# A change to a kernel

A Trainium2 kernel in raw Bass. Each change is traced through the code before it is run; then its result is given, and at the end why.

## The inputs

From the reference program:

~~~python
kernel_name = 'mk_prb_d1_jaxref_r4_1b933d'
~~~

The reference program's inputs, by name, type and shape:

~~~text
L0_attn_x: float32 [8, 1024, 256]
L0_attn_w_qkv: float32 [256, 768]
L0_attn_b_qkv: float32 [768]
L0_attn_w_out: float32 [256, 256]
L0_attn_b_out: float32 [256]
L0_ffn_W_Q: float32 [256, 256]
L0_ffn_W_K: float32 [256, 256]
L0_ffn_W_O: float32 [256, 256]
L0_ffn_W_inv: float32 [256, 256]
L0_ffn_V_fwd: float32 [8, 256, 64]
L0_ffn_W_fwd: float32 [8, 256, 64]
L0_ffn_U_fwd: float32 [8, 256, 64]
L0_ffn_b_fwd: float32 [8, 256]
L0_ffn_V_inv: float32 [8, 256, 64]
L0_ffn_W_inv_exp: float32 [8, 256, 64]
L0_ffn_U_inv: float32 [8, 256, 64]
L0_ffn_b_inv: float32 [8, 256]
L0_ffn_router_w1: float32 [256, 256]
L0_ffn_router_b1: float32 [256]
L0_ffn_router_w2: float32 [8, 256]
L0_ffn_router_b2: float32 [8]
L0_ffn_alpha_bi: float32 []
L0_ffn_expert_bias: float32 [8]
~~~

## The kernel

This version passes the check below. Parts that the changes do not touch are left out, as marked.

~~~python
from contextlib import ExitStack
from concourse import mybir
F32 = mybir.dt.float32
F32R = mybir.dt.float32r
BF16 = mybir.dt.bfloat16
I32 = mybir.dt.int32
ALU = mybir.AluOpType
ACT = mybir.ActivationFunctionType
AX_X = mybir.AxisListType.X
P = 128
WINDOW = 64
N_GLOBAL = 4
LN_EPS = 1e-5
MASKED = -1e30
LOWEST = -3e38
RSQRT_START = 0x5F3759DF
class Seq:
    def __init__(self, engine, steps=None):
        self.e, self.steps, self.n, self.met = engine, steps, 0, {}
    def wait_ge(self, sem, count):
        if count > self.met.get(id(sem), 0):
            self.met[id(sem)] = count
            self.e.wait_ge(sem, count)
    def step(self, ins):
        ins.then_inc(self.steps)
        self.n += 1
    def wait_step(self):
        self.wait_ge(self.steps, self.n)
class Plan:
    def __init__(self):
        self.stages, self.count, self.place, self.turn, self.slot = [], {}, {}, {}, {}
    def add(self, kind, *key, uses=()):
        self.stages.append((kind, *key))
        self.count[kind] = self.count.get(kind, 0) + 1
        self.place[(kind, *key)] = self.count[kind]
        for what in uses:
            self.turn[what] = self.turn.get(what, 0) + 1
            self.slot[(kind, *key), what] = self.turn[what]
    def nth(self, kind, *key):
        return self.place.get((kind, *key), 0)
    def use(self, what, kind, *key):
        return self.slot[(kind, *key), what]
# ... lines 43 to 45 left out
):
    NB, S, D = x.shape
    KE, _, R = V_fwd.shape
    HD = 16
    NH = D // HD
    NG = N_GLOBAL
    NL = NH - NG
    KR = KE * R
    DB = D // P
    KB = KR // P
    C = 512
    NC = S // C
    T = C // P
    ST = S // P
    CHUNKS = NB * NC
    SCALE = float(HD) ** -0.5
    BW = P + WINDOW
    HALF = C // 2
# ... lines 64 to 69 left out
    G16 = 6 * HD
    KSTK = G16 + 3
    RIGHT = (0, 1, 2, 0, 1, 0)
    STACK = ((slice(0, 3 * HD), None), (slice(3 * HD, 4 * HD), (0, 1)), (slice(4 * HD, 5 * HD), (1, 2)), (slice(5 * HD, 6 * HD), (0, 2)))
    VW = HD + 1
    def tiles(c):
# ... lines 76 to 82 stand in the diff
    def exp_use():
        turns["exp"] += 1
        return f"he{turns['exp'] % 4}"
    def fold_use():
        turns["fold"] += 1
        return f"bank{(turns['fold'] - 1) % 8}"
    where = {}
# ... lines 90 to 141 stand in the diff
    add("bias_parts")
    add("settle")
    add("keep", 0)
    add("stacks", 0, "local")
    add("stacks", 0, "global")
    add("bias_in")
# ... lines 148 to 323 stand in the diff
            return ctx.enter_context(nc.sbuf_tensor(name, shape, dt))
        def sem(name):
            return ctx.enter_context(nc.semaphore(name))
# ... lines 327 to 332 left out
        bias_rows = sb("bias_rows", [KSTK, D], BF16)
        spread = sb("spread", [KSTK, 2 * KB, P], BF16)
# ... lines 335 to 344 stand in the diff
        l_bias = sb("l_bias", [P, 2])
        inv_n = sb("inv_n", [P, ST])
        QS_W = NH * C // 2
# ... lines 348 to 356 left out
        QS = carve(QS_W).bitcast(BF16).rearrange("p (h t) -> p h t", h=NH)
# ... lines 358 to 364 stand in the diff
        CH = sb("CH", [P, DB, C], F32R)
        CL = sb("CL", [P, DB, C], F32R)
        rest = sb("rest", [P, 2, C])
        carry = sb("carry", [P, DB])
        stats = sb("stats", [P, T, 6])
        mv = sb("mv", [P, T, 2])
        var = sb("var", [P, 4, T])
# ... lines 372 to 381 left out
        PH = sb("PH", [P, 2, C], F32R)
        PL = sb("PL", [P, 2, C], F32R)
# ... lines 384 to 390 stand in the diff
        ctok = sb("ctok", [P, T, D])
        cinv = sb("cinv", [P, 2, T, 4])
        logit_f = craw[:, 0, :]
        PS = ctx.enter_context(nc.psum_tensor("PS", [P, 8, 512], F32))
        parts_d = nc.dram_tensor("parts_d", (2, D, 3, C), BF16, kind="Internal").ap()
        peak_d = [nc.dram_tensor(f"peak_d_{n}", (3 * k, C), BF16, kind="Internal").ap() for n, k in (("local", NL), ("global", NG))]
        xr = x.rearrange("n (c t p) d -> n c p t d", c=NC, t=T)
        outr = out.rearrange("n (c t p) d -> n c p t d", c=NC, t=T)
# ... lines 399 to 401 left out
        rWQ, rWK, rWI, rWO, rR1, tWI, tR1, rOUT = (raw((DB, D)) for _ in range(8))
        rQKV = prod[:, :, :].rearrange("p a b -> p (a b)").rearrange("p (b d) -> p b d", b=DB)
# ... lines 404 to 410 stand in the diff
        borow = HE[0:1, 2, 256:256 + D]
# ... lines 412 to 424 left out
        FOLDS = ((rWQ, rV[0], COL_X, KR), (rWK, rV[2], COL_C, KR), (rWQ, tR1, COL_R, D), (gQ, tR1, COL_R + D, D),
                 (gQ, rV[1], COL_X + KR, KR), (gK, rV[3], COL_C + KR, KR))
        bank_read = [sem(f"bank{i}_read_out") for i in range(8)]
# ... lines 428 to 435 stand in the diff
        peak_out = [sem(f"peak_out{i}") for i in range(2)]
        peak_in = [sem(f"peak_in{i}") for i in range(2)]
        raw_in = [sem(f"raw_in{i}") for i in range(5)]
        tok_done, turned, xhi, xlo, carried, chi, clo = (sem(n) for n in ("tok_done", "turned", "xhi", "xlo", "carried", "chi", "clo"))
        parts_ps, part1, part3, local_in, global_in, kept = (sem(n) for n in ("parts_ps", "part1", "part3", "local_in", "global_in", "kept"))
# ... lines 441 to 443 left out
        lpeaks_ps, gpeaks_ps, lscores_ps, gscores_ps, ctx_turned, ctx_hi, out_ps = (
            sem(n) for n in ("lpeaks_ps", "gpeaks_ps", "lscores_ps", "gscores_ps", "ctx_turned", "ctx_hi", "out_ps"))
        dve_step, pool_step, blank, cleared, selected, readied = (sem(n) for n in ("dve_step", "pool_step", "blank", "cleared", "selected", "readied"))
        columns_ps, biases_in, split_hi, split_lo, turned_w, fold_ps = (sem(n) for n in ("columns_ps", "biases_in", "split_hi", "split_lo", "turned_w", "fold_ps"))
        fold_hi, out_hi, out_lo, bparts_in, bias_in = (sem(n) for n in ("fold_hi", "out_hi", "out_lo", "bparts_in", "bias_in"))
        def psum(i, rows=P, lo=0, hi=512):
            return PS[0:rows, i, lo:hi]
# ... lines 451 to 464 left out
        def out_of_bank(*stage):
            i = bank_of(*stage)
            return bank_read[i], use(f"bank{i}", *stage)
        def last_local(ch):
# ... lines 469 to 474 stand in the diff
        def weight_pairs(wcol, src_h, src_l):
# ... lines 476 to 480 left out
        def tensor_program(e):
# ... lines 482 to 487 left out
            def take(i, *stage):
                q.wait_ge(bank_read[i], use(f"bank{i}", *stage) - 1)
            for stage in plan.stages:
# ... lines 491 to 510 left out
                elif kind == "values":
# ... lines 512 to 516 left out
                    for a in range(2):
# ... lines 518 to 523 left out
                        ins = mms(psum(i, lo=a * D, hi=(a + 1) * D), pairs)
# ... lines 525 to 544 stand in the diff
                elif kind == "weight_rows":
# ... lines 546 to 584 left out
                elif kind == "mix":
# ... lines 586 to 593 left out
                    for t in range(T):
                        for u in (UL, UH)[part:] if part else (UH, UL):
                            ins = e.matmul(out_half(t), (PH, PL)[part][:, h, t * P:(t + 1) * P], u[:, j, :], start=False, stop=False,
                                           skip_group_check=True)
# ... lines 598 to 621 stand in the diff
                    q.wait_ge(peak_split[which], ch + 1)
                    take(4, *stage)
                    ps = PS[0:3 * n, 4, :].bitcast(BF16)
# ... lines 625 to 680 left out
                elif kind == "gav":
# ... lines 682 to 689 left out
                    for g in range(4):
                        ins = e.matmul(PS[32 * g:32 * g + VW, 4, half * HALF + lo:(half + 1) * HALF], Va[:, j, g, :],
                                       HE[:, slots[g // 2], HALF * (g % 2) + lo:HALF * (g % 2 + 1)],
                                       start=(j == 0 and half == 0), stop=last, skip_group_check=True)
                        if g % 2 == 1:
# ... lines 695 to 701 stand in the diff
                        ins = e.transpose(psum(tb, lo=t * P, hi=(t + 1) * P), craw[:, r, t * P:(t + 1) * P], ident[:, :])
# ... lines 703 to 717 stand in the diff
                                ins = e.matmul(out_half(t), a[:, k, t * P:(t + 1) * P], b[:, k, :], start=False,
                                               stop=(k == DB - 1 and a is PL), skip_group_check=True)
# ... lines 720 to 771 left out
        def scalar_program(e):
            q = Seq(e)
            for stage in plan.stages:
# ... lines 775 to 791 left out
                elif kind == "values":
                    ch, u = key
                    i = 2 + u
# ... lines 795 to 808 stand in the diff
                    q.wait_ge(he_read[j], use(f"he{j}", *stage) - 1)
                    e.activation(HE[:, j, :], psum(i), ACT.Gelu, bias=r_bias[:, j % DB:j % DB + 1]).then_inc(bank_read[i])
# ... lines 811 to 873 left out
                elif kind == "cin":
                    ch, grp = key
                    r, cb = grp % 2, 7 if grp else 4
# ... lines 877 to 879 left out
                    q.wait_ge(craw_read[r], use(f"craw{r}", "cout", ch, grp) - 1)
                    e.activation(craw[:, r, :], psum(cb), ACT.Copy).then_inc(bank_read[cb])
                elif kind == "cparts":
# ... lines 883 to 889 stand in the diff
                    q.wait_ge(raw_in[0], 16 * N_RAW[0])
                    e.activation(columns[:, 0:7 * KE], PS[:, i, 0:7 * KE], ACT.Copy).then_inc(bank_read[i])
                    q.wait_ge(bank_read[i], use(f"bank{i}", *stage))
# ... lines 893 to 919 left out
                elif kind == "fold_u":
# ... lines 921 to 923 left out
                    if w:
                        q.wait_ge(*out_of_bank("alpha"))
                        e.activation(UH[:, key[0], :], PS[:, i, 0:D], ACT.Identity, scale=alphac).then_inc(fold_hi)
                    else:
# ... lines 928 to 953 stand in the diff
                        q.wait_step()
# ... lines 955 to 963 left out
                    elif piece == "correct":
                        q.step(e.tensor_scalar(a2, a1, -0.5, 1.5, ALU.mult, ALU.add))
# ... lines 966 to 974 stand in the diff
                    i, c = 2 + k, ch % NC
# ... lines 976 to 1004 left out
                elif kind == "keep":
# ... lines 1006 to 1012 left out
                    if ch % NC == 0:
                        e.memset(KL[0:KSTK, :, 0:WINDOW], 0.0).then_inc(kept)
# ... lines 1015 to 1054 stand in the diff
                    q.wait_step()
# ... lines 1056 to 1097 left out
                elif kind == "product":
# ... lines 1099 to 1103 left out
                    q.wait_ge(bank_read[4], use("bank4", *stage))
                    q.wait_ge(c_ps, nth(*stage))
# ... lines 1106 to 1112 stand in the diff
                        q.wait_ge(fold_ps, len(products))
# ... lines 1114 to 1116 left out
                    e.tensor_tensor(ctok[:, :, grp * 64:(grp + 1) * 64].rearrange("p t (g d) -> p t g d", g=4), raw_t[:, :, :, 0:HD],
                                    cinv[:, r, :, :].unsqueeze(3).to_broadcast([P, T, 4, HD]), ALU.mult).then_inc(bank_read[tb])
# ... lines 1119 to 1128 stand in the diff
                        else:
                            q.wait_ge(phl_read[1], use("phl1", *stage))
# ... lines 1131 to 1136 stand in the diff
                    q.wait_ge(selected, N_SELECT)
# ... lines 1138 to 1200 left out
        def gpsimd_program(e):
            q = Seq(e, pool_step)
            def select(view, pattern, base, cm, op=ALU.is_ge, fill=MASKED, after=0):
                q.wait_ge(selected, after)
                e.affine_select(out=view, in_=view, compare_op=op, fill=fill, base=base, pattern=pattern, channel_multiplier=cm).then_inc(selected)
            for stage in plan.stages:
                kind, key = stage[0], stage[1:]
                if kind == "boot":
# ... lines 1209 to 1222 stand in the diff
                    e.iota(positions[:, :], pattern=[[P, ST]], base=1, channel_multiplier=1).then_inc(selected)
# ... lines 1224 to 1244 left out
        def sync_program(e):
            q = Seq(e)
            def load(dst, src, group):
                e.dma_start(dst, src).then_inc(raw_in[group], 16)
# ... lines 1249 to 1255 stand in the diff
                    load(rows8[:, 0:D], router_w2, 0)
# ... lines 1257 to 1271 left out
                    for dst, src in zip(rU, (U_fwd, U_inv)):
                        for b in range(DB):
# ... lines 1274 to 1283 stand in the diff
                    q.wait_ge(part3, nth("parts", ch, w, DB - 1))
                    q.wait_ge(local_in, 128 * ch)
# ... lines 1286 to 1327 left out
                elif kind == "rows":
                    ch, which = key
                    lo, n = ((NG, NL), (0, NG))[which]
# ... lines 1331 to 1334 left out
                    q.wait_ge(peak_out[which], 16 * (ch + 1))
                    e.dma_start(QS[G16:KSTK, lo:lo + n, :], peak_d[which].rearrange("(a h) t -> a h t", h=n)).then_inc(peak_in[which], 16)
# ... lines 1337 to 1345 stand in the diff
            block.vector(vector_program)
# ... lines 1347 to 1352 left out
def kernel(**inputs):
# ... lines 1354 to 1359 left out
    for name in _INS:
# ... lines 1361 to 1364 left out
        args.append(nc.dram_tensor(f"in_{name}_dram", a.shape, _mybir.dt.from_np(a.dtype), kind="ExternalInput").ap())
    shape = tuple(inputs['L0_attn_x'].shape)
    args.append(nc.dram_tensor("out_0_dram", shape, _mybir.dt.float32, kind="ExternalOutput").ap())
# ... lines 1368 to 1371 left out
~~~

## The check

Each version is built for the chip and then run in the instruction-level simulator with its race detector on. The run must end, and the outputs must be finite and agree with the reference within bounds. A version can fail by a data race, a semaphore race, a deadlock, NaN or inf, wrong values, a read of memory that it has not written, or a refusal by the build. The simulator fills memory that was never written with NaN and refuses most reads of bytes that still belong to an earlier tile.

## Change 1, to the kernel above

~~~diff
--- before.py
+++ after.py
@@ -76,7 +76,7 @@
         return [(j, half) for j in range((c + 1) * T) for half in range(2) if (half + 1) * HALF > (j - c * T) * P]
     plan = Plan()
     add, nth, use = plan.add, plan.nth, plan.use
-    turns = {"score": 0, "exp": 0, "fold": 0}
+    turns = {"score": 0, "exp": 0, "fold": 0, "peak": 0}
     def score_use():
         turns["score"] += 1
         return f"bank{5 + turns['score'] % 2}"
@@ -90,52 +90,126 @@
     def add_on(kind, *key, uses):
         add(kind, *key, uses=uses)
         where[(kind, *key)] = [int(u[-1]) for u in uses]
-    local_pairs = [(t, pair) for t in range(T) for pair in range(NL // 2)]
-    EARLY = 10
-    FILLS = 47
-    FIRST_LOCAL = 3
-    LAST_LOCALS = 2
-    def add_lpeak(ch, t, pair):
-        add_on("lpeak", ch, t, pair, uses=[score_use()])
-    def add_gpeak(ch, t, g):
-        for q in range(ch % NC + 1):
-            add_on("gpeak", ch, t, g, q, uses=[score_use()])
-    def add_turn(ch):
-        for k in range(DB):
-            add("turn", ch, k, uses=[f"bank{2 + k}"])
-    def add_parts(ch):
-        for w in (1, 0):
-            for b in range(DB):
-                add("parts", ch, w, b, uses=[f"bank{2 + b}"])
+    def peak_use():
+        turns["peak"] += 1
+        return f"bank{(5, 6, 7)[turns['peak'] % 3]}"
+    NORM = ("moments", "start", "square", "correct", "square", "correct", "square", "correct", "scale")
+    def add_lpeak(ch, t, grp):
+        add_on("lpeak", ch, t, grp, uses=[peak_use()])
+    def add_gpeak(ch, t, j):
+        add_on("gpeak", ch, t, j, uses=[peak_use()])
+    def add_turn(ch, k):
+        add("turn", ch, k, uses=[f"bank{2 + k}"])
+    def add_parts(ch, w, b):
+        add("parts", ch, w, b, uses=[f"bank{2 + b}"])
+        if b == DB - 1:
             add("parts_out", ch, w)
-    def add_values(ch):
-        for u in range(T // 2):
-            add("values", ch, u, uses=[f"bank{2 + u}"])
-        add("vshift", ch)
+    def add_values(ch, u):
+        add("values", ch, u, uses=[f"bank{2 + u}"])
+        if u == T // 2 - 1:
+            add("vshift", ch)
     def add_hidden(ch, j):
-        add("hidden", ch, j, uses=[f"bank{(4, 7)[j % 2]}", f"he{j}"])
-    NORM = ("moments", "start", "square", "correct", "square", "correct", "square", "correct", "scale")
-    def add_norm(ch, i):
-        add("norm", ch, i)
+        add("hidden", ch, j, uses=[f"bank{2 + j % 2}", f"he{j}"])
+    def add_cout(ch, grp):
+        add("cout", ch, grp, uses=["bank4", f"craw{grp % 2}"])
+    def add_x(ch, j, part):
+        add("x", ch, j, part, uses=["bank2"] if part == 0 else [])
+    def add_c(ch, j, part):
+        add("c", ch, j, part, uses=["bank3"] if part == 0 else [])
+    def add_mix(ch, j, part):
+        add("mix", ch, j, part, uses=[f"phl{j % 2}"] if part else [])
+    def add_lscore(ch, grp, half, pair):
+        add_on("lscore", ch, grp, half, pair, uses=[score_use(), exp_use()])
+    def add_lav(ch, grp, half):
+        add("lav", ch, grp, half, uses=["bank7"] if half == 0 else [])
+        where["lav", ch, grp, half] = [where["lscore", ch, grp, half, pair][1] for pair in range(2)]
+        if half == 1:
+            add("cin", ch, grp)
+    def add_gscore(ch, j, half, pair):
+        add_on("gscore", ch, j, half, pair, uses=[score_use(), exp_use()])
+    def add_gav(ch, j, half):
+        add("gav", ch, j, half, uses=["bank4"] if (j, half) == (0, 0) else [])
+        where["gav", ch, j, half] = [where["gscore", ch, j, half, pair][1] for pair in range(2)]
+        if (j, half) == tiles(ch % NC)[-1]:
+            add("cin", ch, 0)
+    def weave(main, side):
+        done = 0
+        for n, (stage, *key) in enumerate(main):
+            stage(*key)
+            upto = len(side) * (n + 1) // len(main)
+            for other, *other_key in side[done:upto]:
+                other(*other_key)
+            done = upto
+    def local_stages(ch):
+        groups = [(grp, half) for grp in range(1, 1 + NL // 4) for half in range(2)]
+        order = []
+        for n, (grp, half) in enumerate(groups):
+            order += [(add_lscore, ch, grp, half, pair) for pair in range(2)]
+            if n:
+                order.append((add_lav, ch, *groups[n - 1]))
+                if groups[n - 1][1] == 0 and n > 1:
+                    order.append((add_cout, ch, groups[n - 1][0] - 1))
+        return order, [(add_lav, ch, *groups[-1]), (add_cout, ch, groups[-1][0])]
+    def global_stages(ch):
+        order = []
+        tl = tiles(ch % NC)
+        for n, (j, half) in enumerate(tl):
+            order += [(add_gscore, ch, j, half, pair) for pair in range(2)]
+            if n:
+                order.append((add_gav, ch, *tl[n - 1]))
+        return order, [(add_gav, ch, *tl[-1])]
+    def expert_stages(ch):
+        order = []
+        for j in range(2 * KB):
+            if j < 2 * KB - 1:
+                order += [(add_x, ch, j + 1, 0), (add_x, ch, j + 1, 1)]
+            if j:
+                order += [(add_c, ch, j, 0), (add_c, ch, j, 1)]
+            order.append((add_product, ch, j))
+            if j:
+                order += [(add_mix, ch, j - 1, 0), (add_mix, ch, j - 1, 1)]
+        return order
+    def add_product(ch, j):
+        add("product", ch, j, uses=["bank4"])
+    def add_gates(ch):
+        add("gates", ch, uses=["bank7"])
+        add("gate_parts", ch)
+    def peak_stages(ch):
+        c = ch % NC
+        order = [(add_lpeak, ch, t, grp) for t in range(T) for grp in range(NL // 4)] + [(add, "found", ch, 0), (add_rows, ch, 0)]
+        order += [(add_gpeak, ch, t, j) for t in range(T) for j in range(c * T + t + 1)] + [(add, "found", ch, 1)]
+        if ch + 1 < CHUNKS:
+            at_ = len(order) // 3
+            step = (len(order) - at_) // len(NORM)
+            for n in range(len(NORM)):
+                order.insert(at_ + n * (step + 1), (add, "norm", ch + 1, n))
+        return order
+    def add_rows(ch, which):
+        add("rows", ch, which, uses=["bank4"])
     add("boot")
-    for i in range(len(NORM)):
-        add_norm(0, i)
-    add_turn(0)
+    for n in range(len(NORM)):
+        add("norm", 0, n)
+    for k in range(DB):
+        add_turn(0, k)
+    add("load", 1)
     add("consts", uses=["bank4", "bank7"])
     add_on("columns", uses=[fold_use()])
     add("split_qkv")
-    add_parts(0)
-    add_values(0)
+    for w in (1, 0):
+        for b in range(DB):
+            add_parts(0, w, b)
+    for u in range(T // 2):
+        add_values(0, u)
     add_on("alpha", uses=[fold_use()])
-    for i in range(3):
+    for n in range(3):
         for b in range(DB):
-            add_on("turn_w", i, b, uses=[fold_use()])
-    for i in range(2):
+            add_on("turn_w", n, b, uses=[fold_use()])
+    for n in range(2):
         for f in range(DB):
-            add_on("join", i, f, uses=[fold_use()])
-    for i in range(6):
+            add_on("join", n, f, uses=[fold_use()])
+    for n in range(6):
         for d in range(DB):
-            add_on("fold", i, d, uses=[fold_use()])
+            add_on("fold", n, d, uses=[fold_use()])
     add("split_out")
     for w in range(3):
         add_on("bias_row", w, uses=[fold_use()])
@@ -148,176 +222,63 @@
     for j in range(2 * DB):
         add_hidden(0, j)
     add("logits", 0, uses=["bank7", "craw0"])
-    early = list(local_pairs[:EARLY])
-    for i in range(2 * KB):
-        add_on("fold_u", i, uses=[fold_use()])
-        if i >= 3:
-            for t, pair in early[:2]:
-                add_lpeak(0, t, pair)
-            del early[:2]
-    for t, pair in early:
-        add_lpeak(0, t, pair)
+    for n in range(2 * KB):
+        add_on("fold_u", n, uses=[fold_use()])
+    add("residual", 0)
+    add("gates", 0, uses=["bank7"])
+    add("gate_parts", 0)
+    for part in range(2):
+        add_x(0, 0, part)
+    for part in range(2):
+        add_c(0, 0, part)
+    add("weight_rows", 0, uses=["bank7"])
+    add("open", 0, uses=["bank0", "bank1"])
     for ch in range(CHUNKS):
-        c = ch % NC
         nxt = ch + 1 < CHUNKS
+        weave(expert_stages(ch), peak_stages(ch))
+        order, rest_of = local_stages(ch)
+        side = [(add_mix, ch, 7, 0), (add_mix, ch, 7, 1), (add_rows, ch, 1)]
         if nxt:
-            add("load", ch + 1)
-        late = []
-        waiting = []
-        def flush(keep):
-            while waiting:
-                grp = waiting.pop(0)
-                tb = 4 if grp in (1, 2) else 2 + grp % 2
-                add("cout", ch, grp, uses=[f"bank{tb}", f"craw{grp % 2}"])
-            while len(late) > keep:
-                unit = late.pop(0)
-                if unit[0] == "lav":
-                    _, grp, half, slots = unit
-                    add("lav", ch, grp, half, uses=["bank7"] if half == 0 else [])
-                    where["lav", ch, grp, half] = [int(u[-1]) for u in slots]
-                    if half == 1:
-                        add("cin", ch, grp)
-                        waiting.append(grp)
-                else:
-                    _, j, half, slots, closes = unit
-                    add("gav", ch, j, half, uses=["bank4"] if (j, half) == (0, 0) else [])
-                    where["gav", ch, j, half] = [int(u[-1]) for u in slots]
-                    if closes:
-                        add("cin", ch, 0)
-                        waiting.append(0)
-        def local_unit(grp, half, i, slots):
-            if i < 2:
-                he = exp_use()
-                slots.append(he)
-                add_on("lscore", ch, grp, half, i, uses=[score_use(), he])
-            else:
-                late.append(("lav", grp, half, slots))
-                flush(1)
-        side = [("lpeak", t, pair) for t, pair in local_pairs[EARLY:]] + [("found", 0)]
-        locals_ = []
-        for grp in range(1, 1 + NL // 4):
-            for half in range(2):
-                slots = []
-                locals_ += [("local", grp, half, i, slots) for i in range(3)]
-        norm = list(range(len(NORM))) if nxt else []
-        gl = [(t, g) for t in range(T) for g in range(NG)]
-        for k, (t, g) in enumerate(gl):
-            side.append(("gpeak", t, g))
-            if k == 0:
-                side.append(("rows", 0))
-            if k >= FIRST_LOCAL:
-                take = max(1, (len(locals_) - LAST_LOCALS) // (len(gl) - k))
-                side += locals_[:take]
-                del locals_[:take]
-            if k >= 2 and norm:
-                side.append(("with", side.pop(), norm.pop(0)))
-        side += locals_[:-LAST_LOCALS]
-        del locals_[:-LAST_LOCALS]
-        gone = [0, 0]
-        def unit_in(unit):
-            if unit[0] == "with":
-                unit_in(unit[1])
-                add_norm(ch + 1, unit[2])
-            elif unit[0] == "lpeak":
-                add_lpeak(ch, *unit[1:])
-            elif unit[0] == "gpeak":
-                add_gpeak(ch, *unit[1:])
-            elif unit[0] == "found":
-                add("found", ch, unit[1])
-            elif unit[0] == "rows":
-                add("rows", ch, unit[1], uses=["bank4"])
-            else:
-                local_unit(*unit[1:])
-        def fill():
-            gone[0] += 1
-            upto = min(len(side), len(side) * gone[0] // FILLS)
-            for unit in side[gone[1]:upto]:
-                unit_in(unit)
-            gone[1] = upto
-        def add_x(j, midway=None):
-            add("x", ch, j, 0, uses=["bank2"])
-            if midway:
-                midway()
-            add("x", ch, j, 1)
-        def add_c(j):
-            add("c", ch, j, 0, uses=["bank3"])
-            fill()
-            add("c", ch, j, 1)
-        add_x(0)
-        add("gates", ch, uses=["bank7"])
-        fill()
-        add_c(0)
-        add("gate_parts", ch)
-        fill()
-        for j in range(8):
-            if j < 7:
-                add_x(j + 1, fill)
-                fill()
-            if j:
-                add_c(j)
-            else:
-                add("weight_rows", ch, uses=["bank7"])
-            fill()
-            add("product", ch, j, uses=["bank4"])
-            if j:
-                add("mix", ch, j - 1, 0)
-                fill()
-                add("mix", ch, j - 1, 1, uses=[f"phl{(j - 1) % 2}"])
-            else:
-                add("open", ch, uses=["bank0", "bank1"])
-            fill()
-        assert gone[1] == len(side) and not norm
-        add("found", ch, 1)
+            side = [(add_turn, ch + 1, 0)] + side[:2] + [(add_turn, ch + 1, 1), side[2]]
+            side += [(add_parts, ch + 1, w, b) for w in (1, 0) for b in range(DB)]
+            if ch + 2 < CHUNKS:
+                side.append((add, "load", ch + 2))
+        weave(order, side)
         if nxt:
-            add_turn(ch + 1)
-        for unit in locals_:
-            local_unit(*unit[1:])
-        add("mix", ch, 7, 0)
-        add("mix", ch, 7, 1, uses=["phl1"])
-        add("rows", ch, 1, uses=["bank4"])
+            add("keep", ch + 1)
+            add("stacks", ch + 1, "local")
+            add_hidden(ch + 1, 0)
+        add_lav(*rest_of[0][1:])
         if nxt:
-            add_parts(ch + 1)
-        tl = tiles(c)
-        for k, (j, half) in enumerate(tl):
-            slots = []
-            for pair in range(2):
-                slots.append(exp_use())
-                add_on("gscore", ch, j, half, pair, uses=[score_use(), slots[-1]])
-            late.append(("gav", j, half, slots, (j, half) == tl[-1]))
-            flush(1)
-            if k == 0 and nxt:
-                add("keep", ch + 1)
-                add("stacks", ch + 1, "local")
+            add_hidden(ch + 1, 1)
+        add_cout(*rest_of[1][1:])
+        if nxt:
+            add_hidden(ch + 1, 2)
+            add_hidden(ch + 1, 3)
+            add("logits", ch + 1, uses=["bank7", "craw0"])
+        order, rest_of = global_stages(ch)
+        weave(order, [(add_gates, ch + 1)] if nxt else [])
         if nxt:
             add("stacks", ch + 1, "global")
-        flush(0)
-        early = list(local_pairs[:EARLY]) if nxt else []
-        def early_peaks(n):
-            for t, pair in early[:n]:
-                add_lpeak(ch + 1, t, pair)
-            del early[:n]
+            add_values(ch + 1, 0)
+        for stage, *key in rest_of:
+            stage(*key)
         if nxt:
-            add_values(ch + 1)
-        flush(0)
+            add_values(ch + 1, 1)
+            add("weight_rows", ch + 1, uses=["bank7"])
+        add_cout(ch, 0)
         if nxt:
-            add_hidden(ch + 1, 0)
-        early_peaks(2)
+            for part in range(2):
+                add_x(ch + 1, 0, part)
+        for k in range(DB):
+            add_on("cparts", ch, k, uses=[score_use()])
         if nxt:
-            add_hidden(ch + 1, 1)
-        early_peaks(1)
-        for k in range(DB):
-            add("cparts", ch, k, uses=[f"bank{2 + k}"])
+            for part in range(2):
+                add_c(ch + 1, 0, part)
+        add("finish", ch, uses=["phl0", "phl1"])
         if nxt:
-            add_hidden(ch + 1, 2)
-        early_peaks(2)
-        if nxt:
-            add_hidden(ch + 1, 3)
-        early_peaks(2)
-        add("finish", ch, uses=["phl0", "phl1"])
-        early_peaks(1)
-        if nxt:
-            add("logits", ch + 1, uses=["bank7", "craw0"])
-        early_peaks(len(early))
+            add("residual", ch + 1)
+            add("open", ch + 1, uses=["bank0", "bank1"])
     ctx = ExitStack()
     with ctx:
         def sb(name, shape, dt=F32):
@@ -335,10 +296,10 @@
         W2 = sb("W2", [P, DB, KE])
         ident = sb("ident", [P, P])
         ident_b = sb("ident_b", [P, P], BF16)
-        band = sb("band", [P, 2, BW])
-        strip = sb("strip", [P, C])
         mask_l = sb("mask_l", [P, WINDOW], BF16)
         mask_g = sb("mask_g", [P, P], BF16)
+        peak_mask_l = sb("peak_mask_l", [P, 2, P], BF16)
+        peak_mask_g = sb("peak_mask_g", [P, P], BF16)
         q_bias = sb("q_bias", [P, DB])
         k_bias = sb("k_bias", [P, DB])
         r_bias = sb("r_bias", [P, DB])
@@ -358,7 +319,7 @@
         KL = carve(KL_W).bitcast(BF16).rearrange("p (h t) -> p h t", h=NL)
         KG = carve(KG_W).bitcast(BF16).rearrange("p (h t) -> p h t", h=NG)
         parts = carve(PT_W).bitcast(BF16).rearrange("p (w i b t) -> p w i b t", w=2, i=3, b=DB)
-        xt = [sb(f"xt{i}", [P, T, D]) for i in range(2)]
+        xt = sb("xt", [P, T, D])
         tok = sb("tok", [P, T, D])
         XH = sb("XH", [P, DB, C], F32R)
         XL = sb("XL", [P, DB, C], F32R)
@@ -384,7 +345,7 @@
         positions = sb("positions", [P, ST], I32)
         peak = sb("peak", [P, T, NH])
         peak_rest = sb("peak_rest", [P, T, NH])
-        peak_part = sb("peak_part", [P, T, NG])
+        block_peak = [sb(f"block_peak{c}", [P, T, NG, (c + 1) * T]) for c in range(NC)]
         peak_t = [sb(f"peak_t_{n}", [P, T, 3 * k], BF16) for n, k in (("local", NL), ("global", NG))]
         peak_f = sb("peak_f", [3 * NL, C], BF16)
         craw = sb("craw", [P, 2, C])
@@ -404,7 +365,7 @@
         tWO = craw[:, 1, :].rearrange("p (b d) -> p b d", b=DB)
         gQ, gK = rWI, rR1
         rV = [raw((DB, KR)) for _ in range(4)]
-        rU = [t_[:, :, :].rearrange("p t d -> p (t d)").rearrange("p (b k) -> p b k", b=DB) for t_ in (xt[1], ctok)]
+        rU = [t_[:, :, :].rearrange("p t d -> p (t d)").rearrange("p (b k) -> p b k", b=DB) for t_ in (xt, ctok)]
         rows8 = HE[0:KE, 0, :]
         rows8b = HE[0:KE, 1, :]
         columns = HE[:, 2, 0:64]
@@ -428,8 +389,7 @@
         he_read = [sem(f"he{i}_read") for i in range(4)]
         craw_read = [sem(f"craw{i}_read") for i in range(2)]
         phl_read = [sem(f"split{i}_read") for i in range(2)]
-        x_in = [sem(f"x_in{i}") for i in range(2)]
-        stored = [sem(f"stored{i}") for i in range(2)]
+        x_in, residual_in, stored = (sem(n) for n in ("x_in", "residual_in", "stored"))
         parts_out = [sem(f"parts_out{i}") for i in range(2)]
         peak_split = [sem(f"peak_split{i}") for i in range(2)]
         peak_turned = [sem(f"peak_turned{i}") for i in range(2)]
@@ -469,6 +429,8 @@
             return [stage for stage in plan.stages if stage[0] == "lscore" and stage[1] == ch][-1]
         def last_global(ch):
             return [stage for stage in plan.stages if stage[0] == "gscore" and stage[1] == ch][-1]
+        def last_early(ch):
+            return [stage for stage in plan.stages if stage[0] == "gscore" and stage[1] == ch and stage[2] < T][-1] if ch % NC else last_local(ch)
         def av_read(*stage):
             i, k = where[stage]
             return he_read[k], use(f"he{k}", *stage)
@@ -525,20 +487,21 @@
                     ins.then_inc(values_ps)
                 elif kind == "hidden":
                     ch, j = key
-                    i = (4, 7)[j % 2]
+                    i = 2 + j % 2
                     if ch == 0:
                         q.wait_ge(*out_of_bank("fold", 5, 1))
                     take(i, *stage)
                     mms(psum(i), weight_pairs(COL_R + j * P, XH, XL)).then_inc(hidden_ps)
                 elif kind == "logits":
                     ch, = key
-                    q.wait_ge(bank_read[7], use("bank7", "hidden", ch, 3))
+                    q.wait_ge(bank_read[3], use("bank3", "hidden", ch, 3))
+                    take(7, *stage)
                     for j in range(2 * DB):
                         e.matmul(PS[32 * j:32 * j + KE, 7, :], W2[:, j % DB, :], HE[:, j, :], start=True, stop=True,
                                  skip_group_check=True).then_inc(he_read[j])
                 elif kind == "gates":
                     ch, = key
-                    q.wait_ge(bank_read[7], use("bank7", "logits", ch))
+                    take(7, *stage)
                     for t in range(T):
                         ins = e.transpose(psum(7, lo=t * P, hi=(t + 1) * P), logit_f[:, t * P:(t + 1) * P], ident[:, :])
                     ins.then_inc(craw_read[0])
@@ -598,24 +561,35 @@
                     if part == 1:
                         ins.then_inc(phl_read[h])
                 elif kind == "lpeak":
-                    ch, t, pair = key
-                    i, = where[stage]
-                    if t == 0 and pair == 0:
-                        q.wait_ge(local_in, 128 * (ch + 1))
-                        q.wait_ge(kept, ch + 1)
+                    ch, t, grp = key
+                    i, = where[stage]
+                    which = 1 if ch % NC == 0 and t == 0 else 0
+                    q.wait_ge(local_in, 128 * (ch + 1))
+                    q.wait_ge(kept, ch + 1)
                     take(i, *stage)
-                    for a in range(2):
-                        l = 2 * pair + a
-                        ins = e.matmul(psum(i, lo=256 * a, hi=256 * a + BW), QS[0:G16, NG + l, t * P:(t + 1) * P],
-                                       KL[0:G16, l, t * P:t * P + BW], start=(a == 0), stop=(a == 1), skip_group_check=True)
+                    for w in range(2):
+                        e.matmul(PS[64 * w:64 * (w + 1), i, :].rearrange("p (a k) -> p a k", a=4), ident_b[:, 64 * w:64 * (w + 1)],
+                                 peak_mask_l[:, which, :].unsqueeze(1).to_broadcast([P, 4, P]), start=True, stop=False, skip_group_check=True)
+                    for a in range(4):
+                        l = 4 * grp + a
+                        for w in range(2):
+                            q0 = t * P + WINDOW * w
+                            ins = e.matmul(PS[64 * w:64 * (w + 1), i, P * a:P * (a + 1)], QS[0:G16, NG + l, q0:q0 + WINDOW],
+                                           KL[0:G16, l, q0:q0 + P], start=False, stop=(a == 3), skip_group_check=True)
                     ins.then_inc(lpeaks_ps)
                 elif kind == "gpeak":
-                    ch, t, g, kq = key
-                    i, = where[stage]
-                    n = C if kq < ch % NC else (t + 1) * P
+                    ch, t, j = key
+                    i, = where[stage]
+                    diag = j == ch % NC * T + t
                     q.wait_ge(global_in, 128 * (ch + 1))
                     take(i, *stage)
-                    e.matmul(psum(i, hi=n), QS[0:G16, g, t * P:(t + 1) * P], KG[0:G16, g, kq * C:kq * C + n], start=True, stop=True).then_inc(gpeaks_ps)
+                    if diag:
+                        e.matmul(psum(i).rearrange("p (a k) -> p a k", a=4), ident_b[:, :], peak_mask_g[:, :].unsqueeze(1).to_broadcast([P, 4, P]),
+                                 start=True, stop=False, skip_group_check=True)
+                    for g in range(NG):
+                        ins = e.matmul(psum(i, lo=P * g, hi=P * (g + 1)), QS[0:G16, g, t * P:(t + 1) * P], KG[0:G16, g, j * P:(j + 1) * P],
+                                       start=(g == 0 and not diag), stop=(g == 3), skip_group_check=True)
+                    ins.then_inc(gpeaks_ps)
                 elif kind == "rows":
                     ch, which = key
                     n = (NL, NG)[which]
@@ -695,7 +669,7 @@
                             ins.then_inc(he_read[slots[g // 2]])
                 elif kind == "cout":
                     ch, grp = key
-                    r, cb, tb = grp % 2, 7 if grp else 4, 4 if grp in (1, 2) else 2 + grp % 2
+                    r, cb, tb = grp % 2, 7 if grp else 4, 4
                     q.wait_ge(bank_read[cb], use("bank7", "lav", ch, grp, 0) if grp else use("bank4", "gav", ch, 0, 0))
                     take(tb, *stage)
                     for t in range(T):
@@ -703,15 +677,16 @@
                     ins.then_inc(craw_read[r])
                 elif kind == "cparts":
                     ch, k = key
-                    q.wait_ge(bank_read[2], use("bank2", "cout", ch, 0))
-                    take(2 + k, *stage)
+                    i, = where[stage]
+                    q.wait_ge(bank_read[4], use("bank4", "cout", ch, 0))
+                    take(i, *stage)
                     for t in range(T):
-                        ins = e.transpose(psum(2 + k, lo=t * P, hi=(t + 1) * P), ctok[:, t, k * P:(k + 1) * P], ident[:, :])
+                        ins = e.transpose(psum(i, lo=t * P, hi=(t + 1) * P), ctok[:, t, k * P:(k + 1) * P], ident[:, :])
                     ins.then_inc(ctx_turned)
                 elif kind == "finish":
                     ch, = key
                     for k in range(DB):
-                        q.wait_ge(bank_read[2 + k], use(f"bank{2 + k}", "cparts", ch, k))
+                        q.wait_ge(*out_of_bank("cparts", ch, k))
                     for t in range(T):
                         for k in range(DB):
                             for a, b in ((PH, OH), (PH, OL), (PL, OH)):
@@ -795,14 +770,14 @@
                     if ch == 0:
                         q.wait_ge(readied, 1)
                     else:
-                        q.wait_ge(*av_read(*last_global(ch - 1)))
+                        q.wait_ge(*av_read(*last_early(ch - 1)))
                         q.wait_ge(vs_in, 32 * ch)
                     q.wait_ge(values_ps, nth(*stage))
                     tt = ch % NC * T + 2 * u
                     e.activation(Va[:, tt:tt + 2, :, 0:HD], psum(i).rearrange("p (a h d) -> p a h d", a=2, h=NH), ACT.Copy).then_inc(bank_read[i])
                 elif kind == "hidden":
                     ch, j = key
-                    i = (4, 7)[j % 2]
+                    i = 2 + j % 2
                     q.wait_ge(hidden_ps, nth(*stage))
                     if ch == 0:
                         q.wait_ge(*out_of_bank("bias_row", 2))
@@ -883,7 +858,7 @@
                     ch, k = key
                     q.wait_ge(ctx_turned, DB * ch + k + 1)
                     q.wait_ge(phl_read[k], use(f"phl{k}", "mix", ch, 6 + k, 1))
-                    e.activation(PH[:, k, :], psum(2 + k), ACT.Copy).then_inc(ctx_hi)
+                    e.activation(PH[:, k, :], psum(where[stage][0]), ACT.Copy).then_inc(ctx_hi)
                 elif kind == "columns":
                     i, = where[stage]
                     q.wait_ge(columns_ps, 1)
@@ -928,26 +903,23 @@
                         e.activation(UH[:, key[0], :], PS[:, i, 0:D], ACT.Copy).then_inc(fold_hi)
         def vector_program(e):
             q = Seq(e, dve_step)
-            found = {}
             for stage in plan.stages:
                 kind, key = stage[0], stage[1:]
                 if kind == "boot":
                     for view in (l_bias[:, :], rows8b[:, D:D + P]):
                         e.memset(view, 0.0).then_inc(blank)
-                    for view, value in ((ident[:, :], 0.0), (ident_b[:, :], 0.0), (band[:, :, :], 0.0), (strip[:, :], 0.0),
-                                        (spread[:, :, :], 0.0), (mask_l[:, :], 0.0), (mask_g[:, :], 0.0)):
-                        e.memset(view, value).then_inc(cleared)
+                    for view in (ident, ident_b, peak_mask_l, peak_mask_g, spread, mask_l, mask_g):
+                        e.memset(view[:], 0.0).then_inc(cleared)
                 elif kind == "norm":
                     ch, i = key
-                    c, piece = ch % NC, NORM[i]
-                    X = xt[c]
+                    piece = NORM[i]
                     v, a1, a2, y = (var[:, k, :] for k in range(4))
                     q.wait_step()
                     if piece == "moments":
-                        q.wait_ge(x_in[c], 16 * (ch // NC + 1))
+                        q.wait_ge(x_in, 16 * (ch + 1))
                         q.wait_ge(tok_done, ch)
                         for t in range(T):
-                            q.step(e.bn_stats(stats[:, t, :], X[:, t, :]))
+                            q.step(e.bn_stats(stats[:, t, :], tok[:, t, :]))
                         q.wait_step()
                         for t in range(T):
                             q.step(e.bn_aggr(mv[:, t, :], stats[:, t, :]))
@@ -966,9 +938,8 @@
                         q.wait_step()
                         q.step(e.tensor_tensor(y, a2, y, ALU.mult))
                     else:
-                        q.wait_ge(turned, DB * ch)
                         for t in range(T):
-                            ins = e.tensor_scalar(tok[:, t, :], X[:, t, :], mv[:, t, 0:1], var[:, 3, t:t + 1], ALU.subtract, ALU.mult)
+                            ins = e.tensor_scalar(tok[:, t, :], tok[:, t, :], mv[:, t, 0:1], var[:, 3, t:t + 1], ALU.subtract, ALU.mult)
                         ins.then_inc(tok_done)
                 elif kind == "turn":
                     ch, k = key
@@ -1015,40 +986,30 @@
                     else:
                         e.tensor_copy(KL[0:KSTK, :, 0:WINDOW], KL[0:KSTK, :, C:C + WINDOW]).then_inc(kept)
                 elif kind == "lpeak":
-                    ch, t, pair = key
-                    i, = where[stage]
-                    if t == 0 and pair == 0 and ch:
-                        q.wait_ge(peak_split[0], ch)
+                    ch, t, grp = key
+                    i, = where[stage]
+                    q.wait_ge(peak_split[0], ch)
                     q.wait_ge(lpeaks_ps, nth(*stage))
-                    which = 1 if ch % NC == 0 and t == 0 else 0
-                    for a in range(2):
-                        h = NG + 2 * pair + a
-                        ps = psum(i, lo=256 * a, hi=256 * a + BW)
-                        ins = e.tensor_tensor_reduce(ps, ps, band[:, which, :], 1.0, LOWEST, ALU.add, ALU.max, peak[:, t, h:h + 1])
-                    ins.then_inc(bank_read[i])
-                    found[0] = (bank_read[i], use(f"bank{i}", *stage))
+                    e.tensor_reduce(peak[:, t, NG + 4 * grp:NG + 4 * (grp + 1)], psum(i).rearrange("p (a k) -> p a k", a=4), AX_X,
+                                    ALU.max).then_inc(bank_read[i])
                 elif kind == "gpeak":
-                    ch, t, g, kq = key
-                    i, = where[stage]
-                    c = ch % NC
-                    if t == 0 and g == 0 and ch:
-                        q.wait_ge(peak_split[1], ch)
+                    ch, t, j = key
+                    i, = where[stage]
                     q.wait_ge(gpeaks_ps, nth(*stage))
-                    if kq < c:
-                        e.tensor_reduce(peak_part[:, t, g:g + 1], psum(i), AX_X, ALU.max).then_inc(bank_read[i])
-                        q.wait_ge(bank_read[i], use(f"bank{i}", *stage))
-                    else:
-                        n = (t + 1) * P
-                        e.tensor_tensor_reduce(psum(i, hi=n), psum(i, hi=n), strip[:, C - n:C], 1.0, peak_part[:, t, g:g + 1] if c else LOWEST,
-                                               ALU.add, ALU.max, peak[:, t, g:g + 1]).then_inc(bank_read[i])
-                    found[1] = (bank_read[i], use(f"bank{i}", *stage))
+                    e.tensor_reduce(block_peak[ch % NC][:, t, :, j], psum(i).rearrange("p (a k) -> p a k", a=4), AX_X, ALU.max).then_inc(bank_read[i])
                 elif kind == "found":
                     ch, which = key
                     lo, n = ((NG, NL), (0, NG))[which]
                     values_, left = peak[:, :, lo:lo + n], peak_rest[:, :, lo:lo + n]
                     pt = [peak_t[which][:, :, k * n:(k + 1) * n] for k in range(3)]
-                    q.wait_ge(*found[which])
                     q.wait_ge(peak_turned[which], ch)
+                    if which:
+                        q.wait_ge(peak_split[1], ch)
+                        q.wait_ge(*out_of_bank("gpeak", ch, T - 1, (ch % NC + 1) * T - 1))
+                        q.step(e.tensor_reduce(values_, block_peak[ch % NC][:, :, :, :], AX_X, ALU.max))
+                        q.wait_step()
+                    else:
+                        q.wait_ge(*out_of_bank("lpeak", ch, T - 1, NL // 4 - 1))
                     q.step(e.tensor_scalar(pt[0], values_, -1.0, None, ALU.mult))
                     q.wait_step()
                     q.step(e.scalar_tensor_tensor(out=left, in0=values_, scalar=-1.0, in1=pt[0], op0=ALU.mult, op1=ALU.subtract))
@@ -1106,7 +1067,7 @@
                     e.tensor_tensor(prod[:, r, :], psum(3), prod[:, r, :], ALU.mult).then_inc(bank_read[3])
                 elif kind == "cout":
                     ch, grp = key
-                    r, tb = grp % 2, 4 if grp in (1, 2) else 2 + grp % 2
+                    r, tb = grp % 2, 4
                     raw_t = psum(tb).rearrange("p (t g e) -> p t g e", t=T, g=4)
                     q.wait_ge(craw_read[r], use(f"craw{r}", *stage))
                     if ch == 0:
@@ -1119,10 +1080,12 @@
                 elif kind == "cparts":
                     ch, k = key
                     q.wait_ge(ctx_hi, DB * ch + k + 1)
-                    e.tensor_tensor(PL[:, k, :], psum(2 + k), PH[:, k, :].bitcast(F32), ALU.subtract).then_inc(bank_read[2 + k])
+                    i, = where[stage]
+                    e.tensor_tensor(PL[:, k, :], psum(i), PH[:, k, :].bitcast(F32), ALU.subtract).then_inc(bank_read[i])
                 elif kind == "finish":
                     ch, = key
-                    X = xt[ch % NC]
+                    X = xt
+                    q.wait_ge(residual_in, 16 * (ch + 1))
                     for u in range(T // 2):
                         if u == 0:
                             q.wait_ge(out_ps, ch + 1)
@@ -1131,6 +1094,8 @@
                         e.tensor_tensor(X[:, 2 * u:2 * u + 2, :], psum(u).rearrange("p (a d) -> p a d", a=2),
                                         X[:, 2 * u:2 * u + 2, :], ALU.add).then_inc(bank_read[u])
                 elif kind == "consts":
+                    for c in range(NC):
+                        e.memset(block_peak[c][:, :, :, :], LOWEST)
                     for view, value in ((ones1, 1.0), (wstack[:, :, :], 1.0), (Va[:, :, :, :], 1.0)):
                         ins = e.memset(view, value)
                     ins.then_inc(readied)
@@ -1209,14 +1174,15 @@
                     q.wait_ge(cleared, 7)
                     for n, view in enumerate((ident[:, :], ident_b[:, :])):
                         select(view, [[1, P]], 0, -1, ALU.not_equal, 1.0)
-                    for v in range(2):
-                        select(band[:, v, :], [[1, BW]], 0, -1)
-                        select(band[:, v, :], [[-1, BW]], WINDOW, 1, after=3 + 2 * v)
-                    select(band[:, 1, :], [[1, BW]], -WINDOW, 0, after=6)
-                    select(strip[:, :], [[-1, C]], C - P, 1)
                     select(mask_l[:, :], [[-1, WINDOW]], 0, 1)
-                    select(mask_l[:, :], [[1, WINDOW]], WINDOW, -1, after=9)
+                    select(mask_l[:, :], [[1, WINDOW]], WINDOW, -1, after=3)
                     select(mask_g[:, :], [[1, P]], 0, -1)
+                    select(peak_mask_g[:, :], [[-1, P]], 0, 1)
+                    for n, w in enumerate((0, 64)):
+                        rows = slice(w, w + 64)
+                        select(peak_mask_l[rows, :, :], [[0, 2], [1, P]], 0, -1)
+                        select(peak_mask_l[rows, :, :], [[0, 2], [-1, P]], WINDOW, 1, after=7 + 2 * n)
+                    select(peak_mask_l[0:64, 1, :], [[1, P]], -WINDOW, 0, after=10)
                     for n, first in enumerate((0, 3 * HD, 5 * HD)):
                         view = spread[:, :, :].rearrange("r j (a m) -> r (j a) m", a=2)
                         select(view, [[-1, 4 * KB], [0, R]], -first, 1, ALU.not_equal, 1.0, after=11 + n if n else 0)
@@ -1249,7 +1215,7 @@
             for stage in plan.stages:
                 kind, key = stage[0], stage[1:]
                 if kind == "boot":
-                    e.dma_start(xt[0][:, :, :], xr[0, 0]).then_inc(x_in[0], 16)
+                    e.dma_start(tok[:, :, :], xr[0, 0]).then_inc(x_in, 16)
                     q.wait_ge(blank, 2)
                     load(rQKV, w_qkv.rearrange("(b p) d -> p b d", p=P), 4)
                     load(rows8b[:, 0:D], b_inv, 0)
@@ -1274,10 +1240,14 @@
                             load(dst[:, b, :].rearrange("p (k r) -> p k r", k=KE), src[:, b * P:(b + 1) * P, :].rearrange("k p r -> p k r"), 3)
                 elif kind == "load":
                     ch, = key
-                    if ch == 1:
+                    q.wait_ge(turned, DB * ch)
+                    e.dma_start(tok[:, :, :], xr[ch // NC, ch % NC]).then_inc(x_in, 16)
+                elif kind == "residual":
+                    ch, = key
+                    if ch == 0:
                         q.wait_ge(fold_ps, len(products))
-                    q.wait_ge(stored[ch % NC], 16 * (ch // NC))
-                    e.dma_start(xt[ch % NC][:, :, :], xr[ch // NC, ch % NC]).then_inc(x_in[ch % NC], 16)
+                    q.wait_ge(stored, 16 * ch)
+                    e.dma_start(xt[:, :, :], xr[ch // NC, ch % NC]).then_inc(residual_in, 16)
                 elif kind == "parts_out":
                     ch, w = key
                     q.wait_ge(part1, nth("parts", ch, w, DB - 1))
@@ -1337,9 +1307,8 @@
                 elif kind == "finish":
                     ch, = key
                     q.wait_ge(bank_read[1], use("bank1", "open", ch))
-                    e.dma_start(outr[ch // NC, ch % NC], xt[ch % NC][:, :, :]).then_inc(stored[ch % NC], 16)
-            for i in range(NC):
-                q.wait_ge(stored[i], 16 * NB)
+                    e.dma_start(outr[ch // NC, ch % NC], xt[:, :, :]).then_inc(stored, 16)
+            q.wait_ge(stored, 16 * CHUNKS)
         with nc.Block() as block:
             block.tensor(tensor_program)
             block.scalar(scalar_program)
~~~

### Trace

1. Diff in order, without judgement.
- Plan helpers: `peak_use` rotates banks 5, 6, 7. lpeak covers four heads and gpeak covers one 128-key block for four heads. Hidden moves to banks 2/3, cout to bank 4 and cparts to banks 5/6. `weave` replaces the fill code.
- Main plan: gates, weight_rows, x0, c0 and open move ahead of each chunk's loop body.
- SBUF: `band`, `strip`, `peak_part` and one `xt` go; two peak masks and `block_peak` arrive.
- Semaphores: single `x_in`, `residual_in`, `stored`.
- Tensor: take(7) in logits and gates, new peak matmuls.
- Scalar: values waits on `last_early`.
- Vector: in-place norm on `tok`, new peak reductions, new `found`.
- GpSimd: new selects. Sync: load into `tok`, residual into `xt`.

2. Counts on boot. The memsets cover ident, ident_b, peak_mask_l, peak_mask_g, spread, mask_l, mask_g: seven, matching `cleared, 7`. Selects: ident pair 2, mask_l 3 and 4 (`after=3`), mask_g 5, peak_mask_g 6, rows 0:64 7 and 8 (`after=7`), rows 64:128 9 and 10 (`after=9`), last 11 (`after=10`). Spread starts from 11, as before (2+5+1+2+1=11). N_SELECT therefore stays valid.

3. Local mask. The old band kept i in [p, p+64]. The new code takes 64 queries at q0 with KL columns q0..q0+127, keeping i in [r, r+64], at most 127, where r counts from the slice's first partition. The largest slice end is 448+128=576=C+WINDOW. For c=0, t=0 only rows 0:64 see the halo, and the last select masks i<64 there. Whether the channel index counts from the slice is a builder matter; both halves have base 0, consistent with relative counting.

4. Does accumulation in the peak banks hold? For w=0 the mask matmul with start=True clears quadrants 0-1, for w=1 quadrants 2-3, and each writes all 512 columns. The Trainium skill's PSUM page says that clearing is per bank and written quadrant. Head matmuls with start=False then add. In a non-diagonal gpeak, g=0 clears the bank and g=1..3 find clear bits and overwrite; on the diagonal all four add. Each row has an unmasked key, so its maximum is finite and unmasked.

5. Who orders the masks before tensor reads them? Vector waits `selected, N_SELECT` beside the consts code, later increments `kept`, and lpeak waits `kept, ch + 1`. The plan puts consts before keep 0. That closes it on the printed position of the wait.

6. `block_peak`: memset LOWEST in consts. For c=0 blocks j>t stay LOWEST; found reduces [P,T,4,4], for c=1 [P,T,4,8]. The memsets precede the one raising `readied`, which scalar values waits for, then bank_read, tensor, gpeaks_ps, back to vector. `found` waits for the last gpeak, t=3, j=3 or 7, then steps and waits after its reduction. No same-engine stale read remains.

7. `tok` reuse. Load 1 waits turned>=2, load ch waits 2*ch; the tensor reads are then done, and those followed tok_done. x_in reaches 16*(ch+1) with only one transfer in flight. The removed `turned` wait in scale is implied by this load. Load ch+2 comes after both turns of ch+1 in the side list, so sync meets no backward wait.

8. `xt` starts as rU[0]. Residual 0 waits `fold_ps, len(products)`, the old guard for xt[1]. Residual ch waits stored 16*ch, finish waits residual_in 16*(ch+1), and the store waits bank 1. The chain is closed, with the last value 16*CHUNKS.

9. Does hidden(ch+1,0) deadlock with the pending lav? Twelve local exps end on slots he3 and he0. Gelu 0 needs he0, freed by lav(3,1), later in the plan. The hidden matmul needs only bank 2, so tensor goes on to lav(3,1), whose exps scalar issued earlier. Hidden 2 then takes bank 2 after gelu 0. Global exps number 12 or 28, both multiples of four, so the rotation repeats.

10. Open accumulators. lav holds bank 7 from half 0 to cin; the woven side uses banks 0 to 4 and hidden 0 uses 2. gav holds bank 4; gates uses 7, values 2/3. cout(ch,0) comes after cin. x(ch+1,0) and c(ch+1,0) hold 2/3 while cparts uses 5/6. Cout: n=3 gives cout 1, n=5 cout 2, then cout 3. Craw0 runs cout 2, logits, cout 0, and gates sits before the final gav, so cin 0 finds it released.

11. Early values. With ch%NC=0, values for ch+1 write rows 4..7 while gav(ch) reads 0..3. With ch%NC=1 they write rows 0..3, last read by the gav of j=3, which is the gscore with `stage[2] < T` last; its tensor stage precedes values. Both closed by `last_early`.

12. Weave lengths. Expert main is 3+6*7+5=50 entries; peak side is 25+9 or 41+9. Norm inserts at 8+2n or 13+4n keep their order. All side entries are emitted since the last upto equals len(side). Product j follows x j+1 and c j as before; mix 7 is in the next side list before finish. The takes of weight_rows, turn and lav are left out.

13. SBUF shrinks: 4096+1536+2048+64 bytes go, 512+256+256+512 arrive.

14. Weighing: no step ends in a failure. The riskiest new access is the early Va write, closed by the `last_early` wait; next are the 64-row mask slices. What remains is doubt over left-out waits that may depend on the old order. The forecast is a pass.

Verdict before the run: it passes the check (chance of passing: 77 in 100).

### Result

The version passed the check. It also gave the right result on a Trainium2 chip.

## Why change 1 passed

A near version failed with a data race:

~~~text
PsumBankConflict: PSUM bank conflict (core 0): Activation READ(PS) and the earlier PE WRITE(PS) both use PSUM bank 7, partitions 0-31, and nothing orders them: the earlier instruction is PE instruction #162 and engine Activation is only synchronized with PE instructions through #152.
Prior Instruction I-268 :  PE Matmult out=[dt.float32@PS_set+3968:[[4096, 128], [1, 128]]] in=[dt.float32@ident_set:[[128, 128], [1, 128]], dt.float32@craw_set+384:[[1024, 128], [1, 128]]] start_tensor_calc=True stop_tensor_calc=True is_transpose=True tile_size=(128, 128) tile_position=(0, 0)  update:S[craw0_read]++1
[cut]
~~~

From that version to this one:

~~~diff
--- before.py
+++ after.py
@@ -502,5 +502,5 @@
                 elif kind == "gates":
                     ch, = key
-                    q.wait_ge(bank_read[7], use("bank7", "logits", ch))
+                    take(7, *stage)
                     for t in range(T):
                         ins = e.transpose(psum(7, lo=t * P, hi=(t + 1) * P), logit_f[:, t * P:(t + 1) * P], ident[:, :])
~~~

The easiest place to break is chunk 0's prologue. Between `add("logits", 0, ...)` and `add("gates", 0, uses=["bank7"])` stand the `fold_u` stages, and `fold_use` walks all eight banks. With 27 earlier fold uses printed, `fold_u` 4 is turn 32, which is bank 7.

The `gates` turn on bank 7 is therefore two past `logits`. `take(7, *stage)` waits for use minus one and so covers that read-out. The near version waited only for the `logits` use. Its message shows this: the PE write at `PS_set+3968` is 7*512+384, the fourth `gates` transpose, which updates `craw0_read`. The unordered Activation read of bank 7 is likely `fold_u`'s copy into `UH`, since the message does not name it.

The kernel before the change had the same narrow wait. There the early `lpeak` stages and the first `x` stage stood ahead of `gates` on the tensor queue, and their waits on bank read-outs likely protected it; the lines of the `x` stage are left out. The new plan puts `gates` before both.

The deciding rule, that any two engines on one bank and quadrant must be ordered, comes from the message and from the Trainium skill's PSUM page. In later chunks no bank 7 use lies between `logits` and `gates`, so both waits have the same value there.

The trace in hindsight. The forecast was right. The recounts hold: selects end at 11, the expert list has 50 entries, the side lists 25 and 41, and the exps number 12, 12 and 28.

The place the near version broke was not traced. Step 1 lists "take(7) in logits and gates", but step 10 examines only the steady-state order and never the `fold_u` use of bank 7 before chunk 0's `gates`. Step 14 picked the early Va write as the riskiest access instead.

Step 3 rests on how the channel index of a partition slice counts, and step 12 leaves several takes open. The pass settles the takes for the simulator, and the right result on the chip agrees.

To carry over. When a stage is moved in a plan with rotating PSUM banks, list every use of its bank since the stage its wait names, prologue included. Check that the wait covers the latest one, because a stage that used to stand in front may have supplied the missing order.
